# Shorter vector-engine dependency chain in the neighbour-list and attention steps, with columns decoded by integer masks and the x load moved later

A Trainium2 kernel in raw Bass, reviewed for correctness before it was run.

## The reference

~~~python
import numpy as np
import jax
import jax.numpy as jnp
def _softmax(x, axis=-1):
    return jax.nn.softmax(x, axis=axis)
def _gelu(x):
    return jax.nn.gelu(x, approximate=True)
def _silu(x):
    return jax.nn.silu(x)
def _sigmoid(x):
    return jax.nn.sigmoid(x)
def _layernorm(x, axis=-1, eps=1e-5):
    m = jnp.mean(x, axis=axis, keepdims=True)
    v = jnp.var(x, axis=axis, keepdims=True)
    return (x - m) / jnp.sqrt(v + eps)
def _scatter_add(tgt, idx, src, axis=0):
    return tgt.at[idx].add(src)
def _segment_sum(src, seg, n):
    return jax.ops.segment_sum(src, seg, n)
kernel_name = 'mk_adj_resnorm_d2_adj_128_dc43f9'
def setup_inputs(seed: int = 0):
    np.random.seed(seed)
    _w = jnp.asarray
    def _rec_inputs():
        import jax
        import jax.numpy as jnp
        _gk = jax.random.key(seed)
        x = -0.000929 + 1 * jax.random.normal(jax.random.fold_in(_gk, 1), (8192, 128), jnp.float32)
        _a = jax.random.bernoulli(jax.random.fold_in(_gk, 2), 0.00195312, (8192, 8192))
        adj = _a.astype(jnp.int32)
        return x, adj
    x, adj = _rec_inputs()
    def _L0_gnn_setup():
        import jax, jax.numpy as jnp
        import numpy as np
        NEG_BIG = -9000000000000000.0
        LEAKY_SLOPE = 0.2
        key = jax.random.key(seed)
        k1, k2, k3 = jax.random.split(key, 3)
        N, M, D = (8192, 8192, 128)
        qs = jax.random.normal(k1, (N, D), dtype=jnp.float32)
        ks = jax.random.normal(k2, (M, D), dtype=jnp.float32)
        HpGraph_e_k = jax.random.randint(k3, (N, M), 0, 2, dtype=jnp.int32)
        return {'qs': qs, 'ks': ks, 'HpGraph_e_k': HpGraph_e_k}
    _L0_gnn_all = _L0_gnn_setup()
    _L0_gnn_in = {k: v for k, v in _L0_gnn_all.items() if k in ('ks', )}
    del _L0_gnn_all
    def _L1_gnn_setup():
        import jax, jax.numpy as jnp
        import numpy as np
        NEG_INF = -9000000000000000.0
        ALPHA = 0.2
        key = jax.random.key(seed)
        k1, k2, k3, k4 = jax.random.split(key, 4)
        N, F_IN, H, D = (8192, 128, 4, 32)
        h = jax.random.normal(k1, (N, F_IN), dtype=jnp.float32)
        adj = jax.random.randint(k2, (N, N), 0, 2, dtype=jnp.int32)
        W = jax.random.normal(k3, (F_IN, H * D), dtype=jnp.float32) * (1.0 / np.sqrt(F_IN))
        a = jax.random.normal(k4, (1, H, 2 * D), dtype=jnp.float32)
        return {'h': h, 'adj': adj, 'W': W, 'a': a}
    _L1_gnn_all = _L1_gnn_setup()
    _L1_gnn_in = {k: v for k, v in _L1_gnn_all.items() if k in ('W', 'a', )}
    del _L1_gnn_all
    return {
        "x": x,
        "adj": adj,
        "L0_gnn_ks": _L0_gnn_in["ks"],
        "L1_gnn_W": _L1_gnn_in["W"],
        "L1_gnn_a": _L1_gnn_in["a"],
    }
def reference(x, adj, L0_gnn_ks, L1_gnn_W, L1_gnn_a):
    import jax
    import jax.numpy as jnp
    def _L0_gnn_ref(qs, ks, HpGraph_e_k):
        import jax, jax.numpy as jnp
        import numpy as np
        NEG_BIG = -9000000000000000.0
        LEAKY_SLOPE = 0.2
        scores = jnp.einsum('nd,md->nm', qs, ks)
        scores = jax.nn.leaky_relu(scores, negative_slope=LEAKY_SLOPE)
        scores = jnp.where(HpGraph_e_k > 0, scores, NEG_BIG)
        attn = jax.nn.softmax(scores, axis=1)
        return jnp.einsum('nm,md->nd', attn, ks)
    def _L1_gnn_ref(h, adj, W, a):
        import jax, jax.numpy as jnp
        import numpy as np
        NEG_INF = -9000000000000000.0
        ALPHA = 0.2
        N = h.shape[0]
        H = a.shape[1]
        D = a.shape[2] // 2
        Wh = (h @ W).reshape(N, H, D)
        a_src = a[0, :, :D]
        a_dst = a[0, :, D:]
        s_src = jnp.einsum('nhd,hd->nh', Wh, a_src)
        s_dst = jnp.einsum('nhd,hd->nh', Wh, a_dst)
        e = s_src[:, None, :] + s_dst[None, :, :]
        e = jnp.where(e >= 0, e, ALPHA * e)
        e = jnp.where(adj[:, :, None] > 0, e, NEG_INF)
        attention = jax.nn.softmax(e, axis=1)
        h_prime = jnp.einsum('ijh,jhd->ihd', attention, Wh)
        return jax.nn.elu(h_prime.reshape(N, H * D))
    x = _layernorm(x + _L0_gnn_ref(x, L0_gnn_ks, adj), axis=-1)
    x = _layernorm(x + _L1_gnn_ref(x, adj, L1_gnn_W, L1_gnn_a), axis=-1)
    return x
_drawn_inputs = setup_inputs
def setup_inputs(seed=0):
    import zlib
    import numpy as np
    out = dict(_drawn_inputs(seed))
    spreads = {}
    factors = {}
    for name, (base, spread) in spreads.items():
        noise = np.random.default_rng([zlib.crc32(name.encode()), seed]).standard_normal(out[name].shape)
        drawn = base * np.exp(spread * noise) if base else spread * noise
        out[name] = jnp.asarray(drawn.astype(out[name].dtype))
    for name, factor in factors.items():
        out[name] = (out[name] * factor).astype(out[name].dtype)
    return out
~~~

## The kernel before

This version passed the check below.

Parts that the change does not touch are left out, as marked.

~~~python
from contextlib import ExitStack
import concourse.bass as bass
from concourse import mybir
ALU = mybir.AluOpType
ACT = mybir.ActivationFunctionType
F32 = mybir.dt.float32
BF16 = mybir.dt.bfloat16
I32 = mybir.dt.int32
U32 = mybir.dt.uint32
AX = mybir.AxisListType.X
P = 128
PRIMARY = 19
EARLY = 9
SLOTS = 40
SPILL = SLOTS - PRIMARY
FOLD = 8
CHUNK = 64
MASKED = -9.0e15
LEAK = 0.2
EPS = 1e-5
def adj_resnorm_kernel(nc, x, adj, ks, W, a, out):
    N, D = x.shape
    H, HD = a.shape[1], a.shape[2] // 2
    TILES = N // P
    POS = N // FOLD
    NCH = POS // CHUNK
    ROW = D + H
    EXT = D + 2 * H
    wh_dram = nc.dram_tensor("wh_rows", (N, ROW), F32, kind="Internal").ap()
    x1_dram = nc.dram_tensor("x1_rows", (N, D), F32, kind="Internal").ap()
    dst_dram = nc.dram_tensor("dst_rows", (H, N), F32, kind="Internal").ap()
    GROUPS = N // 512
    x_v = x.rearrange("(t p) d -> p t d", p=P)
    with ExitStack() as ctx:
        def sb(name, shape, dt=F32):
            return ctx.enter_context(nc.sbuf_tensor(name, shape, dt))
        def bank(name):
            return ctx.enter_context(nc.psum_tensor(name, [P, 512], F32))
        def sem(name):
            return ctx.enter_context(nc.semaphore(name))
        adj_sb = sb("adj_sb", [P, 2, N], I32)
        hit = sb("hit", [P, 2, N], BF16)
        keys = sb("keys", [P, 2, PRIMARY + 1, ROW])
        weighed = sb("weighed", [P, PRIMARY + 1, D])
        prod = sb("prod", [P, 4, D])
        cand = sb("cand", [P, NCH * 8])
        codes = sb("codes", [P, SLOTS])
        code_int = sb("code_int", [P, SLOTS], I32)
        code_bits = sb("code_bits", [P, SLOTS], I32)
        code_pos_int = sb("code_pos_int", [P, SLOTS], I32)
        grid_bits = sb("grid_bits", [P, FOLD, SLOTS], I32)
        grid = sb("grid", [P, FOLD, SLOTS])
        cols = sb("cols", [P, 2, SLOTS])
        idx = sb("idx", [P, 2, PRIMARY + 1], U32)
        spill_end = sb("spill_end", [P, 2, 2])
        spill_n = sb("spill_n", [P, 1])
        spill_gt = sb("spill_gt", [P, SPILL])
        below_end = sb("below_end", [P, P])
        to_spill = sb("to_spill", [P, 2, P])
        to_row = sb("to_row", [P, 2, P])
        slot_of = sb("slot_of", [P, 1])
        picked = sb("picked", [P, H * SPILL])
        col_spill = sb("col_spill", [P, 1])
# ... lines 64 to 86 left out
        idx_all = sb("idx_all", [P, TILES, PRIMARY + 1], U32)
        slot_all = sb("slot_all", [P, TILES, SPILL])
        end_all = sb("end_all", [P, TILES, 2])
        src_all = sb("src_all", [P, TILES, H])
        edge_sum = sb("edge_sum", [P, TILES])
        pos_high = sb("pos_high", [P, POS // 256], BF16)
        pos_low = sb("pos_low", [P, 256], BF16)
        scaled_id = sb("scaled_id", [P, FOLD + 2, P], BF16)
        fold_bit = sb("fold_bit", [P, FOLD, SLOTS], I32)
        fold_base = sb("fold_base", [P, FOLD, SLOTS])
        pos_iota = sb("pos_iota", [P, P])
        row_iota = sb("row_iota", [P, 1])
        ident = sb("ident", [P, P])
        upper = sb("upper", [P, 2, P])
        ones = sb("ones", [P, SPILL])
        eps_sb = sb("eps_sb", [P, 1])
        w_ext = sb("w_ext", [P, EXT])
        a_sb = weighed[:, 0:2, :].rearrange("p a (g k) -> p (a g) k", k=2 * HD)
        wa = weighed[:, 2, :].rearrange("p (h k) -> p h k", h=H)
# ... lines 106 to 132 left out
        S = {n: sem(n) for n in names}
# ... lines 134 to 137 left out
        T = {n: sem("second_" + n) for n in ("end_copied map_ready mapT_ready mapT_copied spread_ready back_ready e_ready "
# ... lines 139 to 161 left out
        def dense_loads(sp):
            sp.dma_start(x_sb[:, :, :], ks.rearrange("(t p) d -> p t d", p=P)).then_inc(D0["values_in"], 16)
            with sp.Fori(0, TILES) as t:
                sp.wait_ge(D0["pass_done"], t + 1)
# ... lines 166 to 175 left out
            sp.wait_ge(D0["pass_done"], TILES + 1)
            sp.dma_start(x_sb[:, :, :], wh_dram[:, 0:D].rearrange("(t p) d -> p t d", p=P)).then_inc(D1["values_in"], 16)
            with sp.Fori(0, TILES) as t:
                for h in range(H):
# ... lines 180 to 191 left out
        def dense_scalar(act):
            def turn(S, src, dst, m):
# ... lines 194 to 196 left out
                act.activation(dst, ps_toT[:, :], ACT.Copy).then_inc(S["turned_copied"], 1)
            def exp_and_turn(S, n, base):
                act.wait_ge(S["neg_max_ready"], n + 2)
                act.activation(row, row, ACT.Exp, bias=neg_max[:, 0, :],
                               accum_out=rsum[:, 0, 0:1]).then_inc(S["prob_ready"], 1)
                act.wait_ge(S["prob_ready"], n + 2)
                def values_turn(g):
# ... lines 204 to 206 left out
            def root(S, n):
                act.wait_ge(S["var_ready"], n + 2)
                act.activation(ln_var[:, :], mv[:, 0, 1:2], ACT.Ln, bias=eps_sb[:, :]).then_inc(act_chain, 1)
                act.wait_ge(act_chain, n + (TILES + 1 + (TILES if S is D1 else 0)))
                act.activation(rstd[:, 0, :], ln_var[:, :], ACT.Exp, scale=-0.5).then_inc(S["rstd_ready"], 1)
            act.wait_ge(D0["values_in"], 16)
# ... lines 213 to 225 left out
            with act.Fori(0, TILES) as t:
# ... lines 227 to 230 left out
                root(D1, t)
        def dense_vector(dve, restart_chain, link, at):
            def softmax_and_sum(S, n):
                link(nc.vector.scalar_tensor_tensor(row, row, LEAK, row, ALU.mult, ALU.max))
# ... lines 235 to 241 left out
                link(nc.vector.reciprocal(rinv[:, 0, 0:1], rsum[:, 0, 0:1]))
                def add(g):
                    dve.wait_ge(S["summed"], n * GROUPS + g + 2)
                    nc.vector.tensor_tensor(acc, acc, ps_y[:, 0:D], ALU.add).then_inc(S["added"], 1)
                    dve.wait_ge(S["added"], n * GROUPS + g + 2)
                turns(dve, add)
# ... lines 248 to 253 left out
            with dve.Fori(0, TILES) as t:
                restart_chain()
                def copy_scores(c):
                    dve.wait_ge(D0["scored"], t * GROUPS + c + 2)
                    nc.vector.tensor_copy(row[:, bass.ds(c * 512, 512)], ps_back[:, :]).then_inc(D0["score_copied"], 1)
                turns(dve, copy_scores)
                dve.wait_ge(D0["score_copied"], t * GROUPS + GROUPS + 1)
# ... lines 261 to 266 left out
                link(nc.vector.memset(score_spill[:, :], 0.0))
                nc.vector.memset(score_spill[:, :], 0.0).then_inc(D0["pass_done"], 1)
            dve.wait_ge(D0["wh_copied"], TILES + 1)
            with dve.Fori(0, TILES) as t:
                for h in range(H):
# ... lines 272 to 278 left out
                    link(nc.vector.tensor_scalar(hn[:, h * HD:(h + 1) * HD], acc[:, h * HD:(h + 1) * HD],
                                                 rinv[:, 0, 0:1], None, ALU.mult))
                    nc.vector.memset(score_spill[:, :], 0.0).then_inc(D1["pass_done"], 1)
                restart_chain()
                nc.vector.tensor_scalar(elu_low[:, :], hn[:, :], 0.0, None, ALU.min).then_inc(D1["low_ready"], 1)
# ... lines 284 to 289 left out
        def dense_tensor(pe):
            mm = nc.tensor.matmul
            def turn(S, m):
# ... lines 293 to 296 left out
                last.then_inc(S["turned"], 1)
            def sum_values(S, n, base):
                def group(g):
                    turn(S, n * GROUPS + g + base)
                    pe.wait_ge(S["turned_copied"], n * GROUPS + g + (base + 1) + 1)
                    pe.wait_ge(S["added"], n * GROUPS + g + 1)
                    for k in range(4):
# ... lines 304 to 324 left out
                mm(ps_xs[0:H, 0:P], w_ext[:, D:ROW], x1T[:, :], start=True, stop=True)
                mm(ps_wh[:, 0:EXT], x1T[:, :], w_ext[:, :], start=True, stop=True).then_inc(D0["wh_ready"], 1)
            pe.wait_ge(D1["values_in"], 16)
            with pe.Fori(0, TILES) as t:
                for h in range(H):
                    sum_values(D1, t * H + h, 0)
        block = ctx.enter_context(nc.Block())
        @block.sync
        def _(sp):
            sp.dma_start(x_sb[:, :, :], x_v).then_inc(x_in, 16)
            sp.dma_start(w_ext[:, 0:D], W).then_inc(w_in, 16)
            sp.dma_start(a_sb, a.to_broadcast([P, H, 2 * HD])).then_inc(w_in, 16)
            def load_adj(t, b):
                sp.dma_start(adj_sb[:, b, :], adj[bass.ds(t * P, P), :]).then_inc(adj_in[b], 16)
            def store_wh(t, b):
                sp.wait_ge(wh_copied, t + 1)
                sp.dma_start(wh_dram[bass.ds(t * P, P), :], wh_sb[:, b, 0:ROW]).then_inc(stored[b], 16)
            load_adj(0, 0)
            load_adj(1, 1)
            def step(t, half, b):
                sp.wait_ge(hit_ready, t - 1)
                load_adj(t, b)
            step(2, 1, 0)
            step(3, 1, 1)
            def both(t, half, b):
                step(t, half, b)
                store_wh(t - 5, 1 - b)
            step(4, 2, 0)
# ... lines 353 to 362 left out
                    sp.wait_ge(out_stored[b], 16 * (TILES // 2))
            with sp.Else():
                dense_loads(sp)
        @block.gpsimd
        def _(pool):
            nc.gpsimd.iota(pos_high[:, :], [[1, POS // 256]], base=0, channel_multiplier=0,
                           allow_small_or_imprecise_dtypes=True).then_inc(iotas, 1)
            nc.gpsimd.iota(pos_low[:, :], [[1, 256]], base=0, channel_multiplier=0,
                           allow_small_or_imprecise_dtypes=True).then_inc(iotas, 1)
            nc.gpsimd.iota(fold_base[:, :, :], [[POS, FOLD], [0, SLOTS]], base=1, channel_multiplier=0,
                           allow_small_or_imprecise_dtypes=True).then_inc(iotas, 1)
            nc.gpsimd.iota(pos_iota[:, :], [[1, P]], base=0, channel_multiplier=0,
                           allow_small_or_imprecise_dtypes=True).then_inc(iotas, 1)
            nc.gpsimd.iota(row_iota[:, :], [[0, 1]], base=0, channel_multiplier=1,
                           allow_small_or_imprecise_dtypes=True).then_inc(iotas, 1)
            def gather(t, half, b):
                pool.wait_ge(idx_ready, t + 1)
                if not isinstance(t, int) or t >= 2:
                    pool.wait_ge(weighted, t - 1)
                    pool.wait_ge(scored, t - 1)
                pool.sem_inc(settled, 1)
                for s in range(PRIMARY):
                    pool.indirect_dma_start(
                        out=keys[:, b, s, 0:D], out_offset=None, in_=ks,
                        in_offset=bass.IndirectOffsetOnAxis(ap=idx[:, b, s:s + 1], axis=0)
                    ).then_inc(early_gathered[b] if s < EARLY else late_gathered[b], 16)
                pool.wait_ge(spill_idx_ready, t + 1)
                pool.sem_inc(settled, 1)
# ... lines 391 to 393 left out
                ).then_inc(spill_gathered[b], 16)
                nc.gpsimd.tensor_copy(idx_all[:, bass.ds(t, 1), :].rearrange("p a n -> p (a n)"), idx[:, b, :]).then_inc(idx_kept, 1)
            gather(0, 0, 0)
            gather(1, 0, 1)
            tiles_of(pool, gather, 2)
            with pool.If(sparse(pool) == 0):
# ... lines 400 to 403 left out
                def gather2(t, half, b):
                    nc.gpsimd.tensor_copy(idx[:, b, :], idx_all[:, bass.ds(t, 1), :].rearrange("p a n -> p (a n)")).then_inc(T["idx_copied"], 1)
                    pool.wait_ge(T["idx_copied"], t + 1)
                    if not isinstance(t, int) or t >= 2:
                        pool.wait_ge(T["y_ready"], t - 1)
                    pool.sem_inc(settled, 1)
                    for s in range(PRIMARY + 1):
                        pool.indirect_dma_start(
                            out=keys[:, b, s, :], out_offset=None, in_=wh_dram,
                            in_offset=bass.IndirectOffsetOnAxis(ap=idx[:, b, s:s + 1], axis=0)).then_inc(gathered2[b], 16)
                def gather2_free(t, half, b):
                    pool.wait_ge(gathered2[b], half * (16 * PRIMARY + 16))
# ... lines 416 to 422 left out
        def _(act):
            act.preload_act_table_set("natural_log_exp_and_others")
            def hits(t, half, b):
# ... lines 426 to 428 left out
                act.activation(hit[:, b, :], adj_sb[:, b, :], ACT.Relu,
                               accum_out=edge_sum[:, bass.ds(t, 1)]).then_inc(hit_ready, 1)
            def root(t, half, b):
                act.wait_ge(var_ready, t + 1)
# ... lines 433 to 447 left out
            def softmax(t, half, b):
                act.wait_ge(neg_max_ready, t + 1)
                act.activation(prob[:, b, 0, :], score[:, :], ACT.Exp, bias=neg_max[:, b, :],
                               accum_out=rsum[:, b, 0:1]).then_inc(prob_ready, 1)
            def copy_map(t, half, b):
                act.wait_ge(mapT_ready, t + 1)
                if not isinstance(t, int) or t >= 2:
                    act.wait_ge(y_ready, t - 1)
                act.activation(to_row[:, b, :], ps_toT[:, 0:P], ACT.Copy).then_inc(maps_done, 1)
            def weigh(t, half, b, between=None):
                if not isinstance(t, int) or t >= 1:
                    act.wait_ge(y_ready, t)
                act.wait_ge(prob_ready, t + 1)
                for s in range(PRIMARY):
                    if s == PRIMARY // 2 and between is not None:
                        keep_wh(*between)
                    act.activation(weighed[:, s, :], keys[:, b, s, 0:D], ACT.Copy, scale=prob[:, b, 0, s:s + 1])
                act.wait_ge(pf_done, t + 1)
                act.activation(weighed[:, PRIMARY, :], keys[:, b, PRIMARY, 0:D], ACT.Copy,
                               scale=prob_spill[:, b, 0:1]).then_inc(weighted, 1)
            def step(t, half, b, lists=True, attend=True, end=True):
                if end:
                    weigh(t - 2, half - 1, b, None if isinstance(t, int) and t == 2 else (t - 3, half - 2 + b, 1 - b))
# ... lines 471 to 494 left out
            with act.If(sparse(act) == 0):
                def copy_ends(t, half, b):
                    act.activation(spill_end[:, b, :], end_all[:, bass.ds(t, 1), :].rearrange("p a n -> p (a n)"), ACT.Copy).then_inc(T["end_copied"], 1)
                def copy_map2(t, half, b):
                    act.wait_ge(T["mapT_ready"], t + 1)
# ... lines 500 to 503 left out
                def finish2(t, half, b):
# ... lines 505 to 509 left out
                    act.activation(rstd[:, b, :], ln_var[:, :], ACT.Exp, scale=-0.5).then_inc(T["rstd_ready"], 1)
                def step2(t, half, b, maps=True, attend=True, end=True):
                    if maps:
                        if not isinstance(t, int) or t >= 2:
# ... lines 514 to 527 left out
            with act.Else():
                dense_scalar(act)
        @block.vector
        def _(dve):
            count = [0]
            dot_written = [0] * PRIMARY
            def restart_chain():
                dve.sem_clear(dve_chain)
                count[0] = 0
            def link(ins):
                count[0] += 1
                ins.then_inc(dve_chain, 1)
                dve.wait_ge(dve_chain, count[0])
            def at(buf, t):
                return buf[:, bass.ds(t, 1), :].rearrange("p a n -> p (a n)")
            def spread_over(ap, n, d):
                return ap.rearrange("p (a d) -> p a d", a=1).to_broadcast([P, n, d])
            def each(ap, n, d):
                return ap.rearrange("p (n a) -> p n a", a=1).to_broadcast([P, n, d])
            nc.vector.memset(ones[:, :], 1.0)
            nc.vector.memset(eps_sb[:, :], EPS)
            dve.wait_ge(iotas, 5)
            link(nc.vector.tensor_scalar(ident[:, :], pos_iota[:, :], row_iota[:, 0:1], None, ALU.is_equal))
            link(nc.vector.tensor_scalar(upper[:, 0, :], pos_iota[:, :], row_iota[:, 0:1], None, ALU.is_gt))
            link(nc.vector.tensor_scalar(upper[:, 1, :], pos_iota[:, :], row_iota[:, 0:1], None, ALU.is_ge))
            for k in range(FOLD):
                nc.vector.tensor_scalar(scaled_id[:, k, :], ident[:, :], float(POS * 2 ** k), None, ALU.mult)
                nc.vector.memset(fold_bit[:, k, :], 2 ** k)
            nc.vector.tensor_scalar(scaled_id[:, FOLD, :], ident[:, :], 256.0, None, ALU.mult)
            nc.vector.tensor_scalar(scaled_id[:, FOLD + 1, :], ident[:, :], 1.0, None, ALU.mult).then_inc(consts, 1)
            dve.wait_ge(w_in, 32)
            for k, lo in ((0, HD), (1, 0)):
                link(nc.vector.tensor_tensor(wa, w_ext[:, 0:D].rearrange("p (h k) -> p h k", h=H),
                                             a_sb[:, :, lo:lo + HD], ALU.mult))
                link(nc.vector.tensor_reduce(w_ext[:, D + k * H:D + (k + 1) * H], wa, AX, ALU.add))
            nc.vector.memset(score_spill[:, :], 0.0).then_inc(w_ready, 1)
            dve.wait_ge(x_in, 16)
            def candidates(t, half, b):
                dve.wait_ge(packed, t + 1)
                dve.sem_inc(settled, 1)
                for c in range(NCH):
                    at_c = c * CHUNK % 512
                    last = nc.vector.max(cand[:, 8 * c:8 * c + 8], ps_code[c * CHUNK // 512][:, at_c:at_c + CHUNK])
                last.then_inc(cand_done, 1)
            def largest(dst, src, between=None):
                for r in range(0, SLOTS, 8):
                    for k, step in enumerate((lambda: nc.vector.max(dst[:, r:r + 8], src),
                                              lambda: nc.vector.match_replace(src, dst[:, r:r + 8], src, 0.0))):
                        if r + 8 * k < SLOTS:
                            count[0] += 1
                            written = count[0]
                            step().then_inc(dve_chain, 1)
                            if between is not None:
                                between(r // 4 + k)
                            dve.wait_ge(dve_chain, written)
            def lists(t, half, b, prev=None):
                dve.wait_ge(cand_done, t + 1)
                dve.sem_inc(settled, 1)
                largest(codes[:, :], cand[:, :])
                link(nc.vector.tensor_copy(code_int[:, :], codes[:, :]))
                nc.vector.tensor_scalar(code_bits[:, :], code_int[:, :], POS.bit_length() - 1, None,
                                        ALU.logical_shift_right)
                link(nc.vector.tensor_scalar(code_pos_int[:, :], code_int[:, :], POS - 1, None, ALU.bitwise_and))
                nc.vector.tensor_tensor(grid[:, :, :], fold_base[:, :, :], spread_over(code_pos_int[:, :], FOLD, SLOTS),
                                        ALU.add)
                link(nc.vector.tensor_tensor(grid_bits[:, :, :], fold_bit[:, :, :],
                                             spread_over(code_bits[:, :], FOLD, SLOTS), ALU.bitwise_and))
                flat = grid[:, :, :].rearrange("p k s -> p (k s)")
                link(nc.vector.scalar_tensor_tensor(flat, grid_bits[:, :, :].rearrange("p k s -> p (k s)"), 0.0, flat,
                                                    ALU.is_gt, ALU.mult))
                if prev is None:
                    largest(cols[:, b, :], flat)
                else:
                    early_gathers(*prev)
                    largest(cols[:, b, :], flat, lambda s: dot(s, prev[0], prev[2]))
                nc.vector.scalar_tensor_tensor(spill_gt[:, :], cols[:, b, PRIMARY:SLOTS], 0.0, ones[:, :], ALU.is_gt,
                                               ALU.mult, accum_out=spill_n[:, :]).then_inc(spill_n_ready, 1)
                if not isinstance(t, int) or t >= 2:
                    dve.wait_ge(idx_kept, t - 1)
                    dve.wait_ge(early_gathered[b], half * (16 * EARLY))
                    dve.wait_ge(late_gathered[b], half * (16 * (PRIMARY - EARLY)))
                    dve.wait_ge(spill_gathered[b], half * 16)
                nc.vector.tensor_scalar(idx[:, b, 0:PRIMARY], cols[:, b, 0:PRIMARY], -1.0, 0.0, ALU.add,
                                        ALU.max).then_inc(idx_ready, 1)
                link(nc.vector.tensor_scalar(at(neg_all, t), cols[:, b, :], 0.0, MASKED, ALU.is_le, ALU.mult))
            def spill_map(t, half, b):
                dve.wait_ge(end_ready, t + 1)
                link(nc.vector.tensor_copy(spill_end[:, b, :], ps_end[:, 0:2]))
                link(nc.vector.tensor_copy(at(end_all, t), spill_end[:, b, :]))
                make_map(b).then_inc(map_ready, 1)
            def make_map(b):
                link(nc.vector.tensor_scalar(below_end[:, :], pos_iota[:, :], spill_end[:, b, 1:2], None, ALU.is_lt))
                return nc.vector.scalar_tensor_tensor(to_spill[:, b, :], pos_iota[:, :], spill_end[:, b, 0:1],
                                                      below_end[:, :], ALU.is_ge, ALU.mult)
            def spill_idx(t, half, b):
                dve.wait_ge(mapT_ready, t + 1)
                link(nc.vector.scalar_tensor_tensor(slot_of[:, :], ps_pick[:, SPILL:SPILL + 1], -1.0,
                                                    row_iota[:, :], ALU.mult, ALU.add))
                link(nc.vector.tensor_scalar(at(slot_all, t), pos_iota[:, 0:SPILL], slot_of[:, 0:1], None, ALU.is_equal))
                link(nc.vector.scalar_tensor_tensor(picked[:, 0:SPILL], pos_iota[:, 0:SPILL], slot_of[:, 0:1],
                                                    ps_pick[:, 0:SPILL], ALU.is_equal, ALU.mult,
                                                    accum_out=col_spill[:, :]))
                nc.vector.tensor_scalar(idx[:, b, PRIMARY:PRIMARY + 1], col_spill[:, :], -1.0, 0.0, ALU.add,
                                        ALU.max).then_inc(spill_idx_ready, 1)
            def early_gathers(t, half, b):
                dve.wait_ge(early_gathered[b], half * (16 * EARLY) + 16 * EARLY)
                dve.sem_inc(settled, 1)
            def late_gathers(t, half, b):
                dve.wait_ge(late_gathered[b], half * (16 * (PRIMARY - EARLY)) + 16 * (PRIMARY - EARLY))
                dve.sem_inc(settled, 1)
            def dot(s, t, b):
                if s >= 4:
                    dve.wait_ge(dve_chain, dot_written[s - 4])
                nc.vector.scalar_tensor_tensor(prod[:, s % 4, :], keys[:, b, s, 0:D], 1.0, at(x_sb, t), ALU.mult,
                                               ALU.mult, accum_out=score[:, s:s + 1]).then_inc(dve_chain, 1)
                count[0] += 1
                dot_written[s] = count[0]
            def spill_dots(t, half, b):
                dve.wait_ge(dve_chain, count[0])
                dve.wait_ge(spill_gathered[b], half * 16 + 16)
                link(nc.vector.scalar_tensor_tensor(prod[:, 0, :], keys[:, b, PRIMARY, 0:D], 1.0,
                                                    ps_xs[:, b * D:(b + 1) * D],
                                                    ALU.mult, ALU.mult, accum_out=score_spill[:, :]))
                nc.vector.tensor_scalar(spread[:, 0:SPILL], at(slot_all, t), score_spill[:, 0:1], None,
                                        ALU.mult).then_inc(scored, 1)
            def maxima(t, half, b):
                dve.wait_ge(back_ready, t + 1)
                link(nc.vector.tensor_copy(score[:, PRIMARY:SLOTS], ps_back[:, 0:SPILL]))
                link(nc.vector.tensor_tensor(score[:, :], score[:, :], at(neg_all, t), ALU.add))
                link(nc.vector.scalar_tensor_tensor(score[:, :], score[:, :], LEAK, score[:, :], ALU.mult, ALU.max))
                link(nc.vector.tensor_reduce(rmax[:, 0:1], score[:, :], AX, ALU.max))
                nc.vector.tensor_scalar(neg_max[:, b, :], rmax[:, 0:1], -1.0, None, ALU.mult).then_inc(neg_max_ready, 1)
            def spill_prob(t, half, b):
                dve.wait_ge(pf_ready, t + 1)
                link(nc.vector.scalar_tensor_tensor(picked[:, 0:SPILL], at(slot_all, t), 1.0, ps_pf[:, 0:SPILL],
                                                    ALU.mult, ALU.mult, accum_out=prob_spill[:, b, 0:1]))
                nc.vector.reciprocal(rinv[:, b, 0:1], rsum[:, b, 0:1]).then_inc(pf_done, 1)
            def norm_stats(zb, b):
                link(nc.vector.bn_stats(stats[:, :], zb))
                return nc.vector.bn_aggr(mv[:, b, :], stats[:, :])
            def norm_a(t, half, b):
                dve.wait_ge(y_ready, t + 1)
                link(nc.vector.scalar_tensor_tensor(z[:, b, :], ps_y[:, 0:D], rinv[:, b, 0:1], at(x_sb, t),
                                                    ALU.mult, ALU.add))
                norm_stats(z[:, b, :], b).then_inc(var_ready, 1)
            def norm_b(t, half, b):
                dve.wait_ge(rstd_ready, t + 1)
                if not isinstance(t, int) or t >= 2:
                    dve.wait_ge(x1_kept, t - 1)
                nc.vector.tensor_scalar(x1[:, b, :], z[:, b, :], mv[:, b, 0:1], rstd[:, b, :], ALU.subtract,
                                        ALU.mult).then_inc(x1_ready, 1)
            def step(t, half, b, lst=True, attend=True, end=True):
                restart_chain()
                prev, last = (t - 1, half - 1 + b, 1 - b), (t - 2, half - 1, b)
                if lst:
                    candidates(t, half, b)
                if end:
                    spill_prob(*last)
                if lst:
                    lists(t, half, b, prev if attend else None)
                elif attend:
                    early_gathers(*prev)
                    for s in range(EARLY):
                        dot(s, t - 1, 1 - b)
                if attend:
                    late_gathers(*prev)
                    for s in range(EARLY, EARLY + 5):
                        dot(s, t - 1, 1 - b)
                if lst:
                    spill_map(t, half, b)
                if attend:
                    for s in range(EARLY + 5, PRIMARY):
                        dot(s, t - 1, 1 - b)
                if lst:
                    spill_idx(t, half, b)
                if attend:
                    spill_dots(*prev)
                if end:
                    norm_a(*last)
                if attend:
                    maxima(*prev)
                if end:
                    norm_b(*last)
                link(nc.vector.memset(score_spill[:, :], 0.0))
            step(0, 0, 0, attend=False, end=False)
            step(1, 0, 1, end=False)
            step(2, 1, 0)
            step(3, 1, 1)
            tiles_of(dve, step)
            step(TILES, TILES // 2, 0, lst=False)
            step(TILES + 1, TILES // 2, 1, lst=False, attend=False)
            restart_chain()
            link(nc.vector.tensor_scalar(bad[:, 0, :], neg_all[:, :, 0], -1.0, None, ALU.is_lt))
            link(nc.vector.tensor_scalar(bad[:, 1, :], end_all[:, :, 1], float(P), None, ALU.is_gt))
            link(nc.vector.tensor_scalar(masked_row[:, 0:TILES * SLOTS], neg_all[:, :, :].rearrange("p t s -> p (t s)"),
                                         -1.0, None, ALU.is_gt))
# ... lines 724 to 726 left out
            link(nc.vector.tensor_reduce(bad_n[:, :], bad[:, 0:3, :].rearrange("p k t -> p (k t)"), AX, ALU.add))
            nc.vector.memset(score_spill[:, :], 0.0).then_inc(bad_ready, 1)
            for S in (D0, D1):
                for name in S:
                    if not name.endswith("_in") and name != "stored":
                        dve.sem_inc(S[name], 1)
            dve.wait_ge(bad_summed, 1)
            nc.vector.tensor_scalar(flag[:, :], ps_end[0:1, 0:1], 1.0, None, ALU.min).then_inc(flag_ready, 1)
            with dve.If(sparse(dve) == 0):
                def maps2(t, half, b):
                    dve.wait_ge(T["end_copied"], t + 1)
                    make_map(b).then_inc(T["map_ready"], 1)
                def scores2a(t, half, b):
                    dve.wait_ge(gathered2[b], half * (16 * PRIMARY + 16) + (16 * PRIMARY + 16))
                    nc.vector.tensor_tensor(
                        spread[:, :].rearrange("p (h s) -> p h s", h=H), spread_over(at(slot_all, t), H, SPILL),
                        each(keys[:, b, PRIMARY, D:ROW], H, SPILL), ALU.mult).then_inc(T["spread_ready"], 1)
                    link(nc.vector.tensor_tensor(e[:, :, 0:PRIMARY],
                                                 keys[:, b, 0:PRIMARY, D:ROW].rearrange("p s h -> p h s"),
# ... lines 746 to 781 left out
                def norm2_b(t, half, b):
# ... lines 783 to 789 left out
                    nc.vector.tensor_scalar(x1[:, b, :], z[:, b, :], mv[:, b, 0:1], rstd[:, b, :], ALU.subtract,
                                            ALU.mult).then_inc(T["out_ready"], 1)
                def step2(t, half, b, maps=True, attend=True, end=True):
                    restart_chain()
                    prev = (t - 1, half - 1 + b, 1 - b)
# ... lines 795 to 821 left out
        def _(pe):
            mm = nc.tensor.matmul
            def pack(t, half, b, halves):
                if 0 in halves:
                    pe.wait_ge(hit_ready, t + 1)
# ... lines 827 to 847 left out
            def back(t, half, b):
                pe.wait_ge(scored, t + 1)
                pe.wait_ge(maps_done, t + 1)
                mm(ps_back[:, 0:SPILL], to_row[:, b, :], spread[:, 0:SPILL], start=True, stop=True).then_inc(back_ready, 1)
            def ends(t, half, b):
                pe.wait_ge(spill_n_ready, t + 1)
                mm(ps_end[:, 0:1], upper[:, 0, :], spill_n[:, :], start=True, stop=True)
                mm(ps_end[:, 1:2], upper[:, 1, :], spill_n[:, :], start=True, stop=True).then_inc(end_ready, 1)
            def maps(t, half, b):
                pe.wait_ge(map_ready, t + 1)
# ... lines 858 to 872 left out
            def weighted_sum(t, half, b):
# ... lines 874 to 876 left out
                sum_rows(weighed, b, y_ready)
            def step(t, half, b, lst=True, attend=True, end=True):
                prev, last = (t - 1, half - 1 + b, 1 - b), (t - 2, half - 1, b)
                if end:
# ... lines 881 to 888 left out
                if more:
                    pack(t + 1, half + b, 1 - b, (1,))
                if attend:
                    back(*prev)
                    probs(*prev)
                if end:
                    finish(*last)
            pe.wait_ge(consts, 1)
            pe.wait_ge(w_ready, 1)
            pe.wait_ge(x_in, 16)
            pack(0, 0, 0, (0, 1))
            step(0, 0, 0, attend=False, end=False)
            step(1, 0, 1, end=False)
            step(2, 1, 0)
            step(3, 1, 1)
            with pe.Fori(0, (TILES - 6) // 2) as q:
                for b in range(2):
                    step(q * 2 + (4 + b), q + 2, b)
            step(TILES - 2, TILES // 2 - 1, 0)
            step(TILES - 1, TILES // 2 - 1, 1)
            step(TILES, TILES // 2, 0, lst=False)
            step(TILES + 1, TILES // 2, 1, lst=False, attend=False)
            pe.wait_ge(bad_ready, 1)
            mm(ps_end[0:1, 0:1], bad_n[:, :], ones[:, 0:1], start=True, stop=True).then_inc(bad_summed, 1)
            with pe.If(sparse(pe) == 0):
                def maps2(t, half, b):
# ... lines 915 to 918 left out
                def back2(t, half, b):
                    pe.wait_ge(T["spread_ready"], t + 1)
                    pe.wait_ge(T["mapT_copied"], t + 1)
                    mm(ps_back[:, 0:H * SPILL], to_row[:, b, :], spread[:, :], start=True, stop=True).then_inc(T["back_ready"], 1)
                def probs2(t, half, b):
                    pe.wait_ge(T["prob_ready"], t + 1)
                    mm(ps_pf[:, 0:H * SPILL], to_spill[:, b, :], prob[:, b, :, PRIMARY:SLOTS], start=True,
                       stop=True).then_inc(T["pf_ready"], 1)
                def step2(t, half, b, maps=True, attend=True, end=True):
                    prev = (t - 1, half - 1 + b, 1 - b)
                    if maps:
# ... lines 930 to 945 left out
_INS = ["x", "adj", "L0_gnn_ks", "L1_gnn_W", "L1_gnn_a"]
def kernel(**inputs):
# ... lines 948 to 952 left out
    for name in _INS:
        v = np.ascontiguousarray(inputs[name])
        arrays[f"in_{name}_dram"] = v
        args.append(nc.dram_tensor(f"in_{name}_dram", v.shape, mybir.dt.from_np(v.dtype), kind="ExternalInput").ap())
    out = nc.dram_tensor("out_dram", inputs["x"].shape, F32, kind="ExternalOutput").ap()
# ... lines 958 to 960 left out
~~~

## The change

The change cuts vector-engine work and stalls in each tile step. Columns are decoded with one and/or instruction into integers offset by N, so a zero still means an empty slot. A new `mark` counts an instruction without waiting for it, and independent dots fill the resulting gaps. The chain restart moves to a point inside `maxima` where everything is already waited for, which removes a memset per step. The primary mask and the softmax reciprocal move earlier, and the first adjacency tile loads ahead of x.

~~~diff
--- before.py
+++ after.py
@@ -45,11 +45,10 @@
         prod = sb("prod", [P, 4, D])
         cand = sb("cand", [P, NCH * 8])
         codes = sb("codes", [P, SLOTS])
         code_int = sb("code_int", [P, SLOTS], I32)
-        code_bits = sb("code_bits", [P, SLOTS], I32)
-        code_pos_int = sb("code_pos_int", [P, SLOTS], I32)
         grid_bits = sb("grid_bits", [P, FOLD, SLOTS], I32)
+        grid_cols = sb("grid_cols", [P, FOLD, SLOTS], I32)
         grid = sb("grid", [P, FOLD, SLOTS])
         cols = sb("cols", [P, 2, SLOTS])
         idx = sb("idx", [P, 2, PRIMARY + 1], U32)
         spill_end = sb("spill_end", [P, 2, 2])
@@ -92,9 +91,9 @@
         pos_high = sb("pos_high", [P, POS // 256], BF16)
         pos_low = sb("pos_low", [P, 256], BF16)
         scaled_id = sb("scaled_id", [P, FOLD + 2, P], BF16)
         fold_bit = sb("fold_bit", [P, FOLD, SLOTS], I32)
-        fold_base = sb("fold_base", [P, FOLD, SLOTS])
+        fold_base = sb("fold_base", [P, FOLD, SLOTS], I32)
         pos_iota = sb("pos_iota", [P, P])
         row_iota = sb("row_iota", [P, 1])
         ident = sb("ident", [P, P])
         upper = sb("upper", [P, 2, P])
@@ -330,17 +329,17 @@
                     sum_values(D1, t * H + h, 0)
         block = ctx.enter_context(nc.Block())
         @block.sync
         def _(sp):
-            sp.dma_start(x_sb[:, :, :], x_v).then_inc(x_in, 16)
             sp.dma_start(w_ext[:, 0:D], W).then_inc(w_in, 16)
             sp.dma_start(a_sb, a.to_broadcast([P, H, 2 * HD])).then_inc(w_in, 16)
             def load_adj(t, b):
                 sp.dma_start(adj_sb[:, b, :], adj[bass.ds(t * P, P), :]).then_inc(adj_in[b], 16)
             def store_wh(t, b):
                 sp.wait_ge(wh_copied, t + 1)
                 sp.dma_start(wh_dram[bass.ds(t * P, P), :], wh_sb[:, b, 0:ROW]).then_inc(stored[b], 16)
             load_adj(0, 0)
+            sp.dma_start(x_sb[:, :, :], x_v).then_inc(x_in, 16)
             load_adj(1, 1)
             def step(t, half, b):
                 sp.wait_ge(hit_ready, t - 1)
                 load_adj(t, b)
@@ -368,9 +367,9 @@
             nc.gpsimd.iota(pos_high[:, :], [[1, POS // 256]], base=0, channel_multiplier=0,
                            allow_small_or_imprecise_dtypes=True).then_inc(iotas, 1)
             nc.gpsimd.iota(pos_low[:, :], [[1, 256]], base=0, channel_multiplier=0,
                            allow_small_or_imprecise_dtypes=True).then_inc(iotas, 1)
-            nc.gpsimd.iota(fold_base[:, :, :], [[POS, FOLD], [0, SLOTS]], base=1, channel_multiplier=0,
+            nc.gpsimd.iota(fold_base[:, :, :], [[POS, FOLD], [0, SLOTS]], base=N, channel_multiplier=0,
                            allow_small_or_imprecise_dtypes=True).then_inc(iotas, 1)
             nc.gpsimd.iota(pos_iota[:, :], [[1, P]], base=0, channel_multiplier=0,
                            allow_small_or_imprecise_dtypes=True).then_inc(iotas, 1)
             nc.gpsimd.iota(row_iota[:, :], [[0, 1]], base=0, channel_multiplier=1,
@@ -533,11 +532,13 @@
             dot_written = [0] * PRIMARY
             def restart_chain():
                 dve.sem_clear(dve_chain)
                 count[0] = 0
-            def link(ins):
+            def mark(ins):
                 count[0] += 1
                 ins.then_inc(dve_chain, 1)
+            def link(ins):
+                mark(ins)
                 dve.wait_ge(dve_chain, count[0])
             def at(buf, t):
                 return buf[:, bass.ds(t, 1), :].rearrange("p a n -> p (a n)")
             def spread_over(ap, n, d):
@@ -551,18 +552,17 @@
             link(nc.vector.tensor_scalar(upper[:, 0, :], pos_iota[:, :], row_iota[:, 0:1], None, ALU.is_gt))
             link(nc.vector.tensor_scalar(upper[:, 1, :], pos_iota[:, :], row_iota[:, 0:1], None, ALU.is_ge))
             for k in range(FOLD):
                 nc.vector.tensor_scalar(scaled_id[:, k, :], ident[:, :], float(POS * 2 ** k), None, ALU.mult)
-                nc.vector.memset(fold_bit[:, k, :], 2 ** k)
+                nc.vector.memset(fold_bit[:, k, :], POS * 2 ** k)
             nc.vector.tensor_scalar(scaled_id[:, FOLD, :], ident[:, :], 256.0, None, ALU.mult)
             nc.vector.tensor_scalar(scaled_id[:, FOLD + 1, :], ident[:, :], 1.0, None, ALU.mult).then_inc(consts, 1)
             dve.wait_ge(w_in, 32)
             for k, lo in ((0, HD), (1, 0)):
                 link(nc.vector.tensor_tensor(wa, w_ext[:, 0:D].rearrange("p (h k) -> p h k", h=H),
                                              a_sb[:, :, lo:lo + HD], ALU.mult))
                 link(nc.vector.tensor_reduce(w_ext[:, D + k * H:D + (k + 1) * H], wa, AX, ALU.add))
             nc.vector.memset(score_spill[:, :], 0.0).then_inc(w_ready, 1)
-            dve.wait_ge(x_in, 16)
             def candidates(t, half, b):
                 dve.wait_ge(packed, t + 1)
                 dve.sem_inc(settled, 1)
                 for c in range(NCH):
@@ -584,17 +584,15 @@
                 dve.wait_ge(cand_done, t + 1)
                 dve.sem_inc(settled, 1)
                 largest(codes[:, :], cand[:, :])
                 link(nc.vector.tensor_copy(code_int[:, :], codes[:, :]))
-                nc.vector.tensor_scalar(code_bits[:, :], code_int[:, :], POS.bit_length() - 1, None,
-                                        ALU.logical_shift_right)
-                link(nc.vector.tensor_scalar(code_pos_int[:, :], code_int[:, :], POS - 1, None, ALU.bitwise_and))
-                nc.vector.tensor_tensor(grid[:, :, :], fold_base[:, :, :], spread_over(code_pos_int[:, :], FOLD, SLOTS),
-                                        ALU.add)
-                link(nc.vector.tensor_tensor(grid_bits[:, :, :], fold_bit[:, :, :],
-                                             spread_over(code_bits[:, :], FOLD, SLOTS), ALU.bitwise_and))
+                by_fold = spread_over(code_int[:, :], FOLD, SLOTS)
+                mark(nc.vector.scalar_tensor_tensor(grid_cols[:, :, :], by_fold, POS - 1, fold_base[:, :, :],
+                                                    ALU.bitwise_and, ALU.bitwise_or))
+                link(nc.vector.tensor_tensor(grid_bits[:, :, :], fold_bit[:, :, :], by_fold, ALU.bitwise_and))
                 flat = grid[:, :, :].rearrange("p k s -> p (k s)")
-                link(nc.vector.scalar_tensor_tensor(flat, grid_bits[:, :, :].rearrange("p k s -> p (k s)"), 0.0, flat,
+                link(nc.vector.scalar_tensor_tensor(flat, grid_bits[:, :, :].rearrange("p k s -> p (k s)"), 0.0,
+                                                    grid_cols[:, :, :].rearrange("p k s -> p (k s)"),
                                                     ALU.is_gt, ALU.mult))
                 if prev is None:
                     largest(cols[:, b, :], flat)
                 else:
@@ -606,29 +604,35 @@
                     dve.wait_ge(idx_kept, t - 1)
                     dve.wait_ge(early_gathered[b], half * (16 * EARLY))
                     dve.wait_ge(late_gathered[b], half * (16 * (PRIMARY - EARLY)))
                     dve.wait_ge(spill_gathered[b], half * 16)
-                nc.vector.tensor_scalar(idx[:, b, 0:PRIMARY], cols[:, b, 0:PRIMARY], -1.0, 0.0, ALU.add,
+                nc.vector.tensor_scalar(idx[:, b, 0:PRIMARY], cols[:, b, 0:PRIMARY], float(-N), 0.0, ALU.add,
                                         ALU.max).then_inc(idx_ready, 1)
                 link(nc.vector.tensor_scalar(at(neg_all, t), cols[:, b, :], 0.0, MASKED, ALU.is_le, ALU.mult))
             def spill_map(t, half, b):
                 dve.wait_ge(end_ready, t + 1)
-                link(nc.vector.tensor_copy(spill_end[:, b, :], ps_end[:, 0:2]))
-                link(nc.vector.tensor_copy(at(end_all, t), spill_end[:, b, :]))
+                mark(nc.vector.tensor_copy(spill_end[:, b, :], ps_end[:, 0:2]))
+                link(nc.vector.tensor_copy(at(end_all, t), ps_end[:, 0:2]))
                 make_map(b).then_inc(map_ready, 1)
             def make_map(b):
                 link(nc.vector.tensor_scalar(below_end[:, :], pos_iota[:, :], spill_end[:, b, 1:2], None, ALU.is_lt))
                 return nc.vector.scalar_tensor_tensor(to_spill[:, b, :], pos_iota[:, :], spill_end[:, b, 0:1],
                                                       below_end[:, :], ALU.is_ge, ALU.mult)
-            def spill_idx(t, half, b):
+            def spill_idx(t, half, b, between):
                 dve.wait_ge(mapT_ready, t + 1)
-                link(nc.vector.scalar_tensor_tensor(slot_of[:, :], ps_pick[:, SPILL:SPILL + 1], -1.0,
+                mark(nc.vector.scalar_tensor_tensor(slot_of[:, :], ps_pick[:, SPILL:SPILL + 1], -1.0,
                                                     row_iota[:, :], ALU.mult, ALU.add))
-                link(nc.vector.tensor_scalar(at(slot_all, t), pos_iota[:, 0:SPILL], slot_of[:, 0:1], None, ALU.is_equal))
-                link(nc.vector.scalar_tensor_tensor(picked[:, 0:SPILL], pos_iota[:, 0:SPILL], slot_of[:, 0:1],
+                written = count[0]
+                between(PRIMARY - 2)
+                dve.wait_ge(dve_chain, written)
+                mark(nc.vector.scalar_tensor_tensor(picked[:, 0:SPILL], pos_iota[:, 0:SPILL], slot_of[:, 0:1],
                                                     ps_pick[:, 0:SPILL], ALU.is_equal, ALU.mult,
                                                     accum_out=col_spill[:, :]))
-                nc.vector.tensor_scalar(idx[:, b, PRIMARY:PRIMARY + 1], col_spill[:, :], -1.0, 0.0, ALU.add,
+                written = count[0]
+                between(PRIMARY - 1)
+                mark(nc.vector.tensor_scalar(at(slot_all, t), pos_iota[:, 0:SPILL], slot_of[:, 0:1], None, ALU.is_equal))
+                dve.wait_ge(dve_chain, written)
+                nc.vector.tensor_scalar(idx[:, b, PRIMARY:PRIMARY + 1], col_spill[:, :], float(-N), 0.0, ALU.add,
                                         ALU.max).then_inc(spill_idx_ready, 1)
             def early_gathers(t, half, b):
                 dve.wait_ge(early_gathered[b], half * (16 * EARLY) + 16 * EARLY)
                 dve.sem_inc(settled, 1)
@@ -649,20 +653,23 @@
                                                     ps_xs[:, b * D:(b + 1) * D],
                                                     ALU.mult, ALU.mult, accum_out=score_spill[:, :]))
                 nc.vector.tensor_scalar(spread[:, 0:SPILL], at(slot_all, t), score_spill[:, 0:1], None,
                                         ALU.mult).then_inc(scored, 1)
+            def mask_primary(t):
+                mark(nc.vector.tensor_tensor(score[:, 0:PRIMARY], score[:, 0:PRIMARY], at(neg_all, t)[:, 0:PRIMARY], ALU.add))
             def maxima(t, half, b):
                 dve.wait_ge(back_ready, t + 1)
-                link(nc.vector.tensor_copy(score[:, PRIMARY:SLOTS], ps_back[:, 0:SPILL]))
-                link(nc.vector.tensor_tensor(score[:, :], score[:, :], at(neg_all, t), ALU.add))
+                link(nc.vector.tensor_tensor(score[:, PRIMARY:SLOTS], ps_back[:, 0:SPILL], at(neg_all, t)[:, PRIMARY:SLOTS],
+                                             ALU.add))
                 link(nc.vector.scalar_tensor_tensor(score[:, :], score[:, :], LEAK, score[:, :], ALU.mult, ALU.max))
                 link(nc.vector.tensor_reduce(rmax[:, 0:1], score[:, :], AX, ALU.max))
+                restart_chain()
                 nc.vector.tensor_scalar(neg_max[:, b, :], rmax[:, 0:1], -1.0, None, ALU.mult).then_inc(neg_max_ready, 1)
             def spill_prob(t, half, b):
+                mark(nc.vector.reciprocal(rinv[:, b, 0:1], rsum[:, b, 0:1]))
                 dve.wait_ge(pf_ready, t + 1)
-                link(nc.vector.scalar_tensor_tensor(picked[:, 0:SPILL], at(slot_all, t), 1.0, ps_pf[:, 0:SPILL],
-                                                    ALU.mult, ALU.mult, accum_out=prob_spill[:, b, 0:1]))
-                nc.vector.reciprocal(rinv[:, b, 0:1], rsum[:, b, 0:1]).then_inc(pf_done, 1)
+                nc.vector.scalar_tensor_tensor(picked[:, 0:SPILL], at(slot_all, t), 1.0, ps_pf[:, 0:SPILL],
+                                               ALU.mult, ALU.mult, accum_out=prob_spill[:, b, 0:1]).then_inc(pf_done, 1)
             def norm_stats(zb, b):
                 link(nc.vector.bn_stats(stats[:, :], zb))
                 return nc.vector.bn_aggr(mv[:, b, :], stats[:, :])
             def norm_a(t, half, b):
@@ -676,9 +683,10 @@
                     dve.wait_ge(x1_kept, t - 1)
                 nc.vector.tensor_scalar(x1[:, b, :], z[:, b, :], mv[:, b, 0:1], rstd[:, b, :], ALU.subtract,
                                         ALU.mult).then_inc(x1_ready, 1)
             def step(t, half, b, lst=True, attend=True, end=True):
-                restart_chain()
+                if not attend:
+                    restart_chain()
                 prev, last = (t - 1, half - 1 + b, 1 - b), (t - 2, half - 1, b)
                 if lst:
                     candidates(t, half, b)
                 if end:
@@ -695,22 +703,24 @@
                         dot(s, t - 1, 1 - b)
                 if lst:
                     spill_map(t, half, b)
                 if attend:
-                    for s in range(EARLY + 5, PRIMARY):
+                    for s in range(EARLY + 5, PRIMARY - 2 if lst else PRIMARY):
                         dot(s, t - 1, 1 - b)
                 if lst:
-                    spill_idx(t, half, b)
+                    spill_idx(t, half, b, (lambda s: dot(s, t - 1, 1 - b)) if attend else (lambda s: None))
                 if attend:
                     spill_dots(*prev)
+                    mask_primary(t - 1)
                 if end:
                     norm_a(*last)
                 if attend:
                     maxima(*prev)
                 if end:
                     norm_b(*last)
-                link(nc.vector.memset(score_spill[:, :], 0.0))
             step(0, 0, 0, attend=False, end=False)
+            restart_chain()
+            dve.wait_ge(x_in, 16)
             step(1, 0, 1, end=False)
             step(2, 1, 0)
             step(3, 1, 1)
             tiles_of(dve, step)
@@ -894,10 +904,10 @@
                 if end:
                     finish(*last)
             pe.wait_ge(consts, 1)
             pe.wait_ge(w_ready, 1)
+            pack(0, 0, 0, (0, 1))
             pe.wait_ge(x_in, 16)
-            pack(0, 0, 0, (0, 1))
             step(0, 0, 0, attend=False, end=False)
             step(1, 0, 1, end=False)
             step(2, 1, 0)
             step(3, 1, 1)
~~~

## The check

The check is the build for the chip, then a run in the instruction-level simulator with its race detector on. The run must end, and the outputs must be finite and agree with the reference within bounds. The ways it can end:

A. it passes
B. a data race: two accesses to the same memory (SBUF, PSUM or DRAM) that nothing orders, a PSUM bank conflict among them
C. a semaphore race: a wait that different increments can meet, or an increment or clear that is not ordered with a wait and can change what the wait sees
D. deadlock or hang: instructions wait on each other for ever, whether the build finds the cycle, the simulator stops, or the run times out
E. NaN or inf turns up in an output or on the way
F. wrong values: finite, but they differ from the reference by more than the check allows
G. a read of memory that was never written or still holds another tile's data, or an access out of bounds
H. the build refuses the kernel: no space, an operand or instruction that the hardware rules do not allow, or a check of the builder such as low-precision accumulation
I. the chip stops the program with an error

## The review, before the run

**Decode.** POS is 1024 and N is 8192. `fold_base` holds 8192 + 1024k and the masked position is below 1024, so the or gives N + column. `fold_bit` is 1024·2^k, at most 131072, so its fp32 conversion is exact. Columns reach 16383, and `float(-N)` with max 0 restores the index and maps empty slots to 0. The tests `> 0` and `<= 0` keep their meaning. The `mark` on `grid_cols` is covered by the following `link`, which waits for the total. A small doubt is the integer immediate `POS - 1` in a bitwise `scalar_tensor_tensor`; only `tensor_scalar` used one before.

**x load.** The vector engine first reads `x_sb` in step 1's dots, after the moved `x_in` wait. PE waits before step 0. Safe.

**Dots.** `largest` issues 0–8, then 9–13, 14–16, and 17 and 18 inside `spill_idx`. That makes 19, and each from dot 4 on waits for the dot four earlier before reusing `prod`. Safe.

**`spill_map`, `mask_primary`, `maxima`.** Both PSUM copies finish before `make_map`. `spill_dots` waits for every dot before the mask, and the next links cover the mask. The new add has one PSUM operand. Safe.

**Chain restart in steady state.** In `maxima`, `link` on the reduce waits for the whole count before `sem_clear`, and nothing marks afterwards. Every loop trip therefore starts at count 0. Step TILES+1 clears an idle chain, and its `norm_a` links drain the reciprocal's mark before the final restart. Safe.

**Chain restart after step 0.** Step 0 has `attend=False, end=False`, so it ends in `spill_idx`. Let `picked` bring the count to n:
- `written = count[0]` saves n.
- `mark(nc.vector.tensor_scalar(at(slot_all, t), ...))` makes the count n+1.
- `dve.wait_ge(dve_chain, written)` waits only for n.
- The index write increments `spill_idx_ready`, not the chain.

The next line is `restart_chain()`, which clears `dve_chain`. Nothing has waited for n+1. No `spill_dots` runs in step 0 to drain it, and the old linked memset is gone. The `x_in` wait comes after the clear.

The PSUM page of the Trainium skill says sequencer instructions wait only for dispatch of earlier engine work, not its completion. The clear can therefore run while the `slot_all` increment is still to come. If it lands afterwards, step 1 begins with 1. Its first `wait_ge(dve_chain, 1)` in `largest` can then be met by that increment instead of the first max, and later waits run one short. This is the place that deserves the least trust.

**`rsum` in `spill_prob`.** The reciprocal now precedes `dve.wait_ge(pf_ready, t + 1)`, the wait that ordered it after ACT's softmax. In later steps `norm_b` waits on `rstd_ready`, which may cover this if ACT takes the root after the softmax; those lines are not shown.

Step 2 has no such cover, because step 1 has `end=False`. The only wait before it is `packed >= 3`. PE issues `pack(t + 1, ..., (1,))` in step 1 before `back(0)`, and softmax(0) depends on `back(0)` through `neg_max_ready`. So `packed` cannot order softmax(0) before the reciprocal of `rsum[:, 0]`. Sixteen max instructions probably make the value arrive in time, but nothing orders the pair. This second fault comes two steps later.

**Other reuse.** `score` is overwritten by dots only after `pf_ready`. `rinv` is read in `norm_a` after `y_ready`. `picked` is rewritten after chain waits issued behind its earlier use. Safe.

**Deadlock.** The semaphore totals other engines wait on are unchanged, and an extra chain increment only releases waits early.

The unordered clear comes first in time and concerns a semaphore. The `rsum` read is the main rival.

A 0.11, B 0.30, C 0.46, D 0.02, E 0.01, F 0.04, G 0.01, H 0.04, I 0.01

Forecast: C

## The result

The version failed with a semaphore race.

~~~text
SemaphoreRace: DVE (I-1778) clears semaphore 224:dve_chain from 29 to 0 but is not ordered after these increments of it, which may then land after it:
  DVE (I-1775) (incremented it to 29)
~~~

## The repair

A later version passed the same check. Against the failing version:

~~~diff
--- before.py
+++ after.py
@@ -659,20 +659,20 @@
             def maxima(t, half, b):
                 dve.wait_ge(back_ready, t + 1)
                 link(nc.vector.tensor_tensor(score[:, PRIMARY:SLOTS], ps_back[:, 0:SPILL], at(neg_all, t)[:, PRIMARY:SLOTS],
                                              ALU.add))
                 link(nc.vector.scalar_tensor_tensor(score[:, :], score[:, :], LEAK, score[:, :], ALU.mult, ALU.max))
                 link(nc.vector.tensor_reduce(rmax[:, 0:1], score[:, :], AX, ALU.max))
                 restart_chain()
                 nc.vector.tensor_scalar(neg_max[:, b, :], rmax[:, 0:1], -1.0, None, ALU.mult).then_inc(neg_max_ready, 1)
             def spill_prob(t, half, b):
+                dve.wait_ge(pf_ready, t + 1)
                 mark(nc.vector.reciprocal(rinv[:, b, 0:1], rsum[:, b, 0:1]))
-                dve.wait_ge(pf_ready, t + 1)
                 nc.vector.scalar_tensor_tensor(picked[:, 0:SPILL], at(slot_all, t), 1.0, ps_pf[:, 0:SPILL],
                                                ALU.mult, ALU.mult, accum_out=prob_spill[:, b, 0:1]).then_inc(pf_done, 1)
             def norm_stats(zb, b):
                 link(nc.vector.bn_stats(stats[:, :], zb))
                 return nc.vector.bn_aggr(mv[:, b, :], stats[:, :])
             def norm_a(t, half, b):
                 dve.wait_ge(y_ready, t + 1)
                 link(nc.vector.scalar_tensor_tensor(z[:, b, :], ps_y[:, 0:D], rinv[:, b, 0:1], at(x_sb, t),
                                                     ALU.mult, ALU.add))
@@ -711,18 +711,20 @@
                 if attend:
                     spill_dots(*prev)
                     mask_primary(t - 1)
                 if end:
                     norm_a(*last)
                 if attend:
                     maxima(*prev)
                 if end:
                     norm_b(*last)
+                if not attend:
+                    link(nc.vector.memset(score_spill[:, :], 0.0))
             step(0, 0, 0, attend=False, end=False)
             restart_chain()
             dve.wait_ge(x_in, 16)
             step(1, 0, 1, end=False)
             step(2, 1, 0)
             step(3, 1, 1)
             tiles_of(dve, step)
             step(TILES, TILES // 2, 0, lst=False)
             step(TILES + 1, TILES // 2, 1, lst=False, attend=False)
~~~

## Which parts matter

Each of these was run through the same check:

- only the part of the repair at lines 668 to 669 (from `mark(nc.vector.reciprocal(rinv[:, b, 0:1], rsum[:, b, 0:1]))`) of the failing version: failed with a semaphore race, as before
- only the part of the repair at lines 720 to 720 (from `step(0, 0, 0, attend=False, end=False)`) of the failing version: failed with a data race ("RaceCondition: Single-core race (core 0) / READ(rsum) without proper synchronization with prior op WRITE(rsum) which is Activation instruction #6, but this READ is only synchronized with Activation instructions through #4. / Prior Instruction I-900 : ACT Activation wait:S[neg_max_ready]>=1 out=[dt.float32@prob_set:[[320, 128], [1, 40]], dt.float32@rsum_set:[[8, 128], [1, 1]]] in=[dt.float32@score_set:[[40, 128], [1, 40]], dt.float32@neg_max_set:[[2, 128], [1, 1]], 1, 0] func=ActivationFunctionType.Exp  update:S[prob_ready]++1")

## Why

Two faults are present. The first to be reported is the unordered clear of `dve_chain` after step 0.

**The count.** `step(0, 0, 0, attend=False, end=False)` begins with `restart_chain()`, so `dve_chain` starts at 0. It then counts as follows:
- The first `largest` adds five max and four match_replace, reaching 9.
- `code_int` makes 10, the marked `grid_cols` 11, `grid_bits` 12 and the write of `flat` 13.
- The second `largest` adds nine, reaching 22. `neg_all` makes 23.
- `spill_map` marks one copy (24) and links the other (25). The link in `make_map` makes 26.
- `spill_idx` marks `slot_of` (27), `picked` (28) and `at(slot_all, t)` (29).

`written` was saved after `picked`, so `dve.wait_ge(dve_chain, written)` waits for 28. The index write that follows increments `spill_idx_ready`, not the chain. With `attend=False, end=False` nothing else in the step touches the chain.

The next line, `restart_chain()`, clears the semaphore. The tool reports a clear "from 29 to 0" that is not ordered after the increment to 29. By this count, that increment belongs to the `slot_all` write.

The version before drained the chain at this point: it linked the `slot_all` write and ended each step with a linked memset of `score_spill`. The change replaced that link with a mark and removed the memset. In steps with `attend=True` the restart sits in `maxima`, behind a `link` that waits for the whole count. Step 0 has no `maxima`.

**The repair.** The two lines `if not attend:` and `link(nc.vector.memset(score_spill[:, :], 0.0))` raise step 0's count to 30 and wait for 30. That value needs all thirty increments, the one from `slot_all` included, so the clear is now ordered. This cures the fault. With only this part, the semaphore race was no longer reported and the check moved on to a data race.

That data race is the second fault. `mark(nc.vector.reciprocal(rinv[:, b, 0:1], rsum[:, b, 0:1]))` was issued before `dve.wait_ge(pf_ready, t + 1)`. The prior write in the message is an `Exp` waiting for `neg_max_ready` at 1, which is `softmax` with t = 0. The first `spill_prob` runs in step 2, where `last` has t = 0. Nothing ordered its read of `rsum` after that write.

Moving the wait above the reciprocal restores the order, and the full repair passes. This move alone failed with the semaphore race as before, so it has no part in the first message. The passing run needs both parts.

The repaired steps also include TILES + 1, the other step with `attend=False`. There the reciprocal is marked as 1, and the two links of `norm_a` wait for 2 and 3. Nothing is left outstanding, so by the code the memset is not needed there. Leaving it out was not run. A plain `dve.wait_ge(dve_chain, count[0])` before the restart after step 0 should do the same work as the memset; not run.

The integer decode, the offset by N, the later x load, `mask_primary` and the restart in `maxima` are unchanged in the passing version. The evidence does not show whether either fault would have changed an output, since every failing run stopped at the checker.

## On a chip

It could do harm: the PSUM page of the Trainium skill says the sequencer waits only for dispatch of earlier engine instructions, so the clear can run before the `slot_all` increment lands, and every chain wait of step 1 is then one short. The VectorE page says that a same-engine read after a write without a semaphore was measured reading stale data, so lists or scores could be wrong. Whether the increment would really land late on a chip was not run.

## The review in hindsight

The forecast was right, and so was the place. The deciding step was to follow `spill_idx` in the one list-building step without `attend`. It noted that `dve.wait_ge(dve_chain, written)` waits only for n while `slot_all` makes n + 1, and that "No `spill_dots` runs in step 0 to drain it, and the old linked memset is gone." The tool named that clear.

The review left the value as n. Counting the chain increments of step 0 gives 28 and 29, and 29 is the value in the message.

It also found the second fault with the right writer, reader and step: `softmax(0)` against the reciprocal of `rsum[:, 0]` in step 2. The run with only the memset restored reported just that race. Placing it second, because it comes two steps later, was borne out by the order in which the check reported the two.

Its one doubt about the build, the immediate `POS - 1` in a bitwise `scalar_tensor_tensor`, was unfounded: the passing version keeps that instruction.

## What to carry to other kernels

When a waited increment becomes a counted one, find the later wait that covers it on every path to the next clear, to each read or overwrite of what it wrote and to each overwrite of what it read, including first and last steps with parts switched off. Compare the last value waited for with the last value reached: a wait one short leaves the clear unordered unless something else orders it. An instruction moved above a wait, even a wait on another semaphore, loses the order that wait gave its inputs. Mending the first reported race may only uncover the next one.
